# A change to a kernel

A Trainium2 kernel in raw Bass. Each change is traced through the code before it is run; then its result is given, and at the end why.

## The inputs

From the reference program:

~~~python
kernel_name = 'mk_lm_tower_d1_tok_ids256_r4_4ba8a2'
~~~

The reference program's inputs, by name, type and shape:

~~~text
x: int32 [4, 512]
fside_BS_continuous_positions: float32 [4, 512]
L0_tok_emb: float32 [64, 64]
L0_tok_locality_shapes: float32 [64, 4]
L0_tok_w1: float32 [128, 64, 7]
L0_tok_b1: float32 [128]
L0_tok_w2: float32 [64, 128, 5]
L0_tok_b2: float32 [64]
L0_tok_w3: float32 [1, 64, 3]
L0_tok_b3: float32 [1]
L0_tok_multiscale_widths: float32 [4]
L0_tok_scale_weights: float32 [4]
L0_attn_f_in_proj_w: float32 [256, 64]
L0_attn_f_in_proj_b: float32 [256]
L0_attn_f_x_proj_w: float32 [384, 128]
L0_attn_f_x_proj_b: float32 [384]
L0_attn_f_dt_bias: float32 [128]
L0_attn_f_A_log: float32 [128, 16]
L0_attn_f_D_skip: float32 [128]
L0_attn_f_out_proj_w: float32 [64, 128]
L0_attn_f_out_proj_b: float32 [64]
L0_attn_b_in_proj_w: float32 [256, 64]
L0_attn_b_in_proj_b: float32 [256]
L0_attn_b_x_proj_w: float32 [384, 128]
L0_attn_b_x_proj_b: float32 [384]
L0_attn_b_dt_bias: float32 [128]
L0_attn_b_A_log: float32 [128, 16]
L0_attn_b_D_skip: float32 [128]
L0_attn_b_out_proj_w: float32 [64, 128]
L0_attn_b_out_proj_b: float32 [64]
L0_attn_norm_w: float32 [64]
L0_attn_norm_b: float32 [64]
L0_attn_conv_w: float32 [64, 1, 3]
L0_attn_conv_b: float32 [64]
L0_ffn_attention_mask: float32 [8, 1, 1, 1024]
L0_ffn_wr: float32 [64, 1]
L0_ffn_br: float32 [1]
L0_ffn_w1: float32 [64, 256]
L0_ffn_b1: float32 [256]
L0_ffn_w2: float32 [256, 64]
L0_ffn_b2: float32 [64]
~~~

## The kernel

This version passes the check below. Parts that the changes do not touch are left out, as marked.

~~~python
from contextlib import ExitStack
import numpy as np
import concourse.bass as bass
from concourse import mybir
ALU = mybir.AluOpType
ACT = mybir.ActivationFunctionType
F32 = mybir.dt.float32
BF16 = mybir.dt.bfloat16
I32 = mybir.dt.int32
BATCH, SEQ, D = 4, 512, 64
VOCAB = 64
HID = 128
K1, K2, K3 = 7, 5, 3
KD = 3
SCALES = 4
ST = SEQ // 128
TILES = BATCH * ST
DI, HEADS, P_DIM, N_DIM = 128, 8, 16, 16
G = 4
PL = P_DIM // G
FF = 256
CAP = SEQ // 2 - 1
UNITS = 2 * BATCH
LN_EPS = 1e-5
ROUND = 1.5 * 2.0 ** 23
TWO_PI = 6.283185
RE = 6
RT = 6
RX = 5
EARLY = 18
SPLITS = 3
PAIRS = (K1 + 1) // 2
RC = 6
RD = 8
RS = 8
RH = 8
LEAD_DT, LEAD_DECAY, LEAD_DX = 3, 2, 2
LAG = 5
def columns(parts):
    at, out = 0, {}
    for name, n in parts:
        out[name] = (at, at + n)
        at += n
    return out, at
W128, W128_N = columns(
    [("tok_w1", PAIRS * HID), ("embloc", D + 4), ("tok_w2", K2 * D), ("tok_b1", 1), ("b3", 1), ("widths", SCALES), ("sw", SCALES), ("br", 1),
     ("ffn_w2", 2 * D), ("ffn_b1", 2)]
    + [(f"{d}_{n}", k) for d in "fb" for n, k in
       (("xp_dt", DI), ("xp_B", DI), ("xp_C", DI), ("in_bx", 1), ("in_bz", 1), ("xp_bdt", 1), ("dt_bias", 1),
        ("xp_bB", 1), ("xp_bC", 1), ("D_skip", 1), ("A_log", P_DIM), ("out_w", D))])
W64, W64_N = columns(
    [("w3", K3), ("b2", 1), ("norm_w", 1), ("norm_b", 1),
     ("conv_w", KD), ("conv_b", 1), ("ffn_w1", FF), ("wr", 128), ("ffn_b2", 1)]
    + [(f"{d}_{n}", k) for d in "fb" for n, k in (("in_wx", DI), ("in_wz", DI), ("out_b", 1))])
FIRST = PAIRS * HID + D + 4
C128, C128_N = columns(
    [("sel", PL * 128), ("ssum", PL * 32), ("tri", 128), ("place", TILES), ("eps", 1), ("one", 1), ("mean", D), ("centering", D),
     ("eye", D), ("vocab", 1)])
CG = 6
POST = 5
def make_plan():
    plan = {}
    def steps(v, u, s, *which):
        for k, n in which:
            at = (u + (s + k) // P_DIM, (s + k) % P_DIM) if 0 <= u < UNITS else (u, s + k)
            plan.setdefault(at, []).append((n, v))
    ln1 = ((0, "ln1_center"), (1, "ln1_square"), (2, "ln1_var"), (3, "ln1_rstd"), (4, "ln1_out"))
    front_in = ((0, "in_proj_x"), (1, "in_proj_z"))
    front = ((0, "silu"), (1, "x_proj_dt"), (2, "x_proj_B"), (2, "softplus_arg"), (3, "softplus_log"), (3, "x_proj_C"),
             (4, "C_out"), (3, "dt_log1p"), (3, "dt_out"), (4, "dtx_out"), (4, "dt_parts"), (5, "dtx_parts"))
    post_f = ((0, "gate"), (3, "out_proj"), (4, "ln2_square"), (5, "ln2_var"), (6, "ln2_rstd"), (7, "ln2_scale"),
              (10, "ln2_out"))
    post_b = ((0, "gate"), (3, "out_proj"), (4, "h2"), (7, "ln3_center"), (8, "ln3_square"), (9, "ln3_var"),
              (10, "ln3_rstd"), (10, "ln3_out"), (11, "residual"))
    ffn = ((0, "ffn_route"), (1, "ffn_route_copy"), (2, "ffn_col"), (3, "ffn_col_copy"), (4, "ffn_rank0"),
           (5, "ffn_rank1"), (6, "ffn_rank2"), (7, "ffn_rank3"), (8, "ffn_up"), (9, "ffn_gelu"), (11, "ffn_rank_sum"),
           (12, "ffn_mask"), (12, "ffn_down"), (13, "ffn_out"))
    last_post = ((0, "gate"), (1, "out_proj"), (2, "h2"), (3, "ln3_center"), (4, "ln3_square"), (5, "ln3_var"),
                 (6, "ln3_rstd"), (7, "ln3_out"), (8, "residual"), (9, "ffn_route"), (10, "ffn_route_copy"),
                 (11, "ffn_col"), (12, "ffn_col_copy"), *((12, f"ffn_rank{t}") for t in range(ST)), (14, "ffn_up"), (14, "ffn_gelu"),
                 (16, "ffn_rank_sum"), (16, "ffn_mask"), (17, "ffn_down"), (18, "ffn_out"))
    ffn_before = ((0, "ffn_route"), (1, "ffn_route_copy"), (2, "ffn_col"), (3, "ffn_col_copy"), *((4, f"ffn_rank{t}") for t in range(ST)),
                  (4, "ffn_up"), (5, "ffn_gelu"), (6, "ffn_rank_sum"), (7, "ffn_mask"), (7, "ffn_down"), (8, "ffn_out"))
    steps(0, -1, 0, *ln1)
    steps(0, -1, 5, *front_in)
    steps(0, -1, 7, *front)
    steps(1, -1, 11, *ln1)
    steps(1, 0, 0, *front_in)
    for v in range(UNITS):
        if v + 1 < UNITS:
            steps(v + 1, v, 0 if v else 2, *front)
        if v >= 1:
            steps(v - 1, v, POST, *(post_f if v - 1 < BATCH else post_b))
        if v + 2 < BATCH:
            steps(v + 2, v, 6, *ln1)
        if v < BATCH:
            steps(v, v, 11, (0, "conv"), (1, "conv_out"))
        if v == BATCH:
            steps(v, v, CG, (0, "conv_gelu"))
            for b in range(BATCH):
                steps(b, v + b, (CG + 3, 12, 5, 5)[b], (0, "conv_add"))
        if v - 2 >= BATCH:
            steps(v - 2, v, 3, *ffn)
        if v + 2 < UNITS:
            steps(v + 2, v, 14, *front_in)
    steps(UNITS - 1, UNITS, 0, *last_post)
    steps(UNITS - 2, UNITS, 0, *ffn_before)
    slots = [(-1, s) for s in range(EARLY)] + [(u, s) for u in range(UNITS) for s in range(P_DIM)]
    slots += [(UNITS, s) for s in range(32)]
    return plan, slots
PLAN, SLOTS = make_plan()
CORE_SLOTS = [slot for slot in SLOTS if slot[0] >= 0]
def run(kind, *tiles):
    return [(kind, t) for t in tiles]
TOKEN_ORDER = (
    run("hidden1", 0, 1) + run("amp_exponent", 0) + run("envelope", 0, 1) + run("hidden1", 2, 3) + run("wave", 0, 1)
# ... lines 117 to 121 left out
    + run("envelope", 12, 13) + run("wave", 12, 13) + run("envelope", 14, 15) + run("field_out", 2) + run("wave", 14, 15)
    + run("slot", *range(5, EARLY)) + run("field_out", 3))
SLOTS_PE = {5: range(0, 1), 7: range(1, 3), 8: range(3, 7), 13: range(7, 10), 14: range(10, 13), 15: range(13, EARLY)}
SLOTS_POOL = {8: range(0, 5), 14: range(5, EARLY)}
SLOTS_DVE = {15: range(0, EARLY)}
AMPS_AT = 6
def early(slots):
    return [step for s in slots for step in PLAN.get((-1, s), [])]
SHARED_FILLS = {"ln1_center": ["m1"], "ln1_var": ["v1"], "in_proj_x": ["xi"], "in_proj_z": ["z"], "x_proj_dt": ["dt"],
# ... lines 131 to 134 left out
def number_fills():
    out, k = {}, 0
    for slot in SLOTS:
        for name, v in PLAN.get(slot, []):
            for product in SHARED_FILLS.get(name, []):
                out[product, v] = k
                k += 1
    return out
FILL = number_fills()
def build(nc, ids, w64, w128, pos, const, out):
    with ExitStack() as ctx:
        def sb(name, shape, dt=F32):
            return ctx.enter_context(nc.sbuf_tensor(name, shape, dt))
        def sem(name):
            return ctx.enter_context(nc.semaphore(name))
        bank = [ctx.enter_context(nc.psum_tensor(f"bank{i}", [128, 512], F32)) for i in range(8)]
# ... lines 151 to 157 left out
        def w64c(name, k=None):
            a, b = W64[name]
            return w64_sb[:, a:b] if k is None else w64_sb[:, a + k:a + k + 1]
        def w128c(name, k=None):
            a, b = W128[name]
            return w128_sb[:, a:b] if k is None else w128_sb[:, a + k:a + k + 1]
        def constc(name):
            a, b = C128[name]
            return const_sb[:, a:b]
        tok_w2 = w128c("tok_w2").rearrange("c (k o) -> c k o", k=K2)
        sel = constc("sel").rearrange("r (l n) -> r l n", l=PL)
        ssum = constc("ssum").rearrange("r (l n) -> r l n", l=PL)
        mean64 = constc("mean")[0:D, :]
        centering = constc("centering")[0:D, :]
        hot = sb("hot", [128, BATCH, SEQ + K1 - 1], BF16)
        first = w128_sb[:, 0:FIRST]
        first_rest = sb("first_rest", [128, 2, FIRST])
        first_split = sb("first_split", [128, SPLITS, FIRST], BF16)
        loc = sb("loc", [128, TILES, D + 4])
        center = sb("center", [128, TILES])
# ... lines 178 to 192 left out
        amps = sb("amps", [128, TILES, SCALES, D])
        hid1 = sb("hid1", [HID, BATCH, SEQ + K2 - 1])
        hid2 = amps[0:D, :, :, :].rearrange("p j s e -> p (j s e)")[:, 0:BATCH * (SEQ + K3 - 1)].rearrange(
            "p (b t) -> p b t", b=BATCH)
        xd = sb("xd", [128, RX, SEQ])
        nearest = sb("nearest", [128, SCALES, SEQ])
        turn = sb("turn", [128, RT, SCALES, SEQ])
        env = sb("env", [128, RE, SCALES, SEQ])
        h1 = sb("h1", [D, BATCH, SEQ])
        xn = sb("xn", [D, BATCH, SEQ + 2])
        y1n = ids_sb[0:D, :, :].bitcast(F32)
        s_load = [sem(f"s_load{i}") for i in range(6)]
        s_hot = sem("s_hot")
        s_first = sem("s_first")
        s_firsthi = sem("s_firsthi")
        s_pad = sem("s_pad")
        s_gather = sem("s_gather")
        s_ampexp = sem("s_ampexp")
        s_param = sem("s_param")
        s_wgt = sem("s_wgt")
        s_conv1 = sem("s_conv1")
        s_hid1 = sem("s_hid1")
        s_conv2 = sem("s_conv2")
        s_hid2 = sem("s_hid2")
        s_conv3 = sem("s_conv3")
        s_negb3 = sem("s_negb3")
        s_ctxexp = sem("s_ctxexp")
        s_amps = sem("s_amps")
        s_xd = sem("s_xd")
        s_square = sem("s_square")
        s_turned = sem("s_turned")
        s_turn = sem("s_turn")
        s_env = sem("s_env")
        s_sin = sem("s_sin")
        s_wave = sem("s_wave")
        s_last_wave = sem("s_last_wave")
        s_field = sem("s_field")
        s_fielddone = sem("s_fielddone")
        s_h1 = sem("s_h1")
        s_dve = sem("s_dve")
        s_act = sem("s_act")
        s_fill = [sem("s_fill0"), sem("s_fill1")]
        s_evac = [sem("s_evac0"), sem("s_evac1")]
        def filled(eng, product, v):
            eng.wait_ge(s_fill[FILL[product, v] % 2], FILL[product, v] // 2 + 1)
        def evacuated(eng, product, v):
            eng.wait_ge(s_evac[FILL[product, v] % 2], FILL[product, v] // 2 + 1)
        names = ("rstd1 xn sp_arg sp_abs sp_parts dt dtx rest rest2 gate rstd2 sc2 y1n cgelu h1c rstd3 xn3 hx "
                 "rankbits out bias A sel diag outbc outwc").split()
        S = {n: sem("s_" + n) for n in names}
        s_stack = [sem(f"s_stack{g}") for g in range(G)]
        s_outdma = [sem("s_outdma0"), sem("s_outdma1")]
        s_dtrep = sem("s_dtrep")
        s_dxrep = sem("s_dxrep")
        s_decay = sem("s_decay")
        s_drive = sem("s_drive")
        s_state = sem("s_state")
        s_hc = sem("s_hc")
        s_ysum = sem("s_ysum")
        arena = [turn[:, i, :, :].rearrange("p s t -> p (s t)") for i in range(RT)]
        arena += [env[:, i, :, :].rearrange("p s t -> p (s t)") for i in range(RE)]
        def cut(i, rows=128):
            return arena[i][0:rows, :].rearrange("p (a t) -> p a t", t=SEQ)
        xi, sp2 = cut(RT + RE - 2)[:, 0:3], cut(RT + RE - 2)[:, 3:4]
        zs, gated = cut(RT + RE - 1)[:, 0:3], cut(RT + RE - 1)[:, 3:4]
        dt, dtx, rest = (cut(RT - 2)[:, i:i + n] for i, n in ((0, 1), (1, 1), (2, 2)))
        sp = cut(RT - 1)[:, 0:3]
        hot_f = hot[:, :, :].rearrange("p b t -> p (b t)").bitcast(F32)
        ln1_x, ln1_sq, ln1_r = hot_f[0:D, 0:SEQ], hot_f[0:D, SEQ:2 * SEQ], first_split[0:D, :, :].rearrange("p i n -> p (i n)").bitcast(F32)[:, 0:SEQ]
        Bt, Ct = hid1[:, 0:2, 0:SEQ], hid1[:, 2:4, 0:SEQ]
        rest2 = first_rest[:, :, 0:SEQ]
        stack = amps[:, :, :, :].rearrange("p j s e -> p (j s e)").rearrange("p (q g t) -> p q g t", q=2, g=G)
        stack_hi = amps[:, :, :, :].rearrange("p j s e -> p (j s e)").bitcast(BF16).rearrange(
            "p (q g t w) -> p q g t w", q=2, g=G, w=2)[:, :, :, :, 1]
        pool_ = [cut(i)[:, k, :] for i in (*range(RT - 2), *range(RT, RT + RE - 2)) for k in range(4)]
        hacc = cut(RT + RE - 3, D)
        pool_ = pool_[:-4]
        ln_a, ln_b = (cut(RT + RE - 4, D)[:, 2 * i:2 * i + 2] for i in range(2))
        pool_ = pool_[:-4] + [nearest[:, i, :] for i in range(4)] + [xd[:, i, :] for i in range(RX)]
        decay, drive, state, hc = ([pool_.pop(0) for _ in range(n)] for n in (RD, RC, RS, RH))
        wrow = pos_sb[:, 0:1, :]
        bits = [hot[:, t, 0:SEQ] for t in range(ST)]
        tie = sb("tie", [128, ST, 128], BF16)
        ones_bf = sb("ones_bf", [128, D], BF16)
        wcol = sb("wcol", [128, ST])
        ffh = pos_sb[:, 1:3, :]
        ffin = hacc[:, 0:2, :]
        mask = hacc[:, 2, :]
        sel_bf = sb("sel_bf", [128, PL, 128], BF16)
        out_wc = sb("out_wc", [128, D])
        out_wsum = sb("out_wsum", [128, 1])
        out_bc = sb("out_bc", [D, 1])
        diag = sb("diag", [D, KD, D])
        neg_A = sb("neg_A", [128, 2, P_DIM])
        dt_b = sb("dt_b", [128, 2])
        block = ctx.enter_context(nc.Block())
        @block.sync
        def _(sp_):
            sp_.dma_start(first, w128[:, 0:FIRST]).then_inc(s_load[5], 16)
            sp_.dma_start(const_sb[:, :], const).then_inc(s_load[3], 16)
            sp_.dma_start(ids_sb[:, :, :], ids).then_inc(s_load[0], 16)
            sp_.dma_start(w128_sb[:, FIRST:], w128[:, FIRST:]).then_inc(s_load[2], 16)
            sp_.dma_start(w64_sb[:, :], w64).then_inc(s_load[1], 16)
            sp_.dma_start(pos_sb[:, :, :], pos).then_inc(s_load[4], 16)
            sources = (cut(RT - 2)[:, 0:2], cut(RT - 2)[:, 2:4], rest2)
            sp_.wait_ge(s_field, TILES)
            for v in range(UNITS):
                sp_.wait_ge(S["rest2"], 2 * v + 2)
                for g in range(G):
                    if v >= 1:
                        sp_.wait_ge(s_dtrep, P_DIM * (v - 1) + PL * (g + 1))
                        sp_.wait_ge(s_dxrep, P_DIM * (v - 1) + PL * (g + 1))
                    for j, source in enumerate(sources):
                        sp_.dma_start(stack[32 * j:32 * j + 32, :, g, :], source[32 * g:32 * g + 32, :, :])\
                           .then_inc(s_stack[g], 16)
            for b in range(BATCH):
                sp_.wait_ge(S["out"], b + 1)
                sp_.dma_start(out[:, b, :], ffin[:, b % 2, :]).then_inc(s_outdma[b % 2], 16)
            for i in range(2):
                sp_.wait_ge(s_outdma[i], 16 * BATCH // 2)
        @block.tensor
        def _(pe):
            mm = nc.tensor.matmul
            pe.wait_ge(s_first, 1)
            for j in range(TILES):
                b, t = divmod(j, ST)
                pe.wait_ge(s_hot, 2 * b + 2)
                for i in range(SPLITS):
                    last = mm(gathered[j // 6][:, (j % 6) * (D + 4):(j % 6 + 1) * (D + 4)],
                              hot[0:VOCAB, b, K1 // 2 + t * 128:K1 // 2 + (t + 1) * 128],
                              first_split[0:VOCAB, i, PAIRS * HID:], start=i == 0, stop=i == SPLITS - 1)
                last.then_inc(s_gather, 1)
            pe.wait_ge(s_pad, 1)
            def conv1(b):
                for k in range(PAIRS):
                    for i in range(SPLITS):
                        last = mm(conv_ps[b][:, :], first_split[:, i, k * HID:(k + 1) * HID], hot[:, b, 2 * k:2 * k + SEQ],
                                  start=k == 0 and i == 0, stop=k == PAIRS - 1 and i == SPLITS - 1)
                last.then_inc(s_conv1, 1)
            def conv2(b):
                pe.wait_ge(s_hid1, b + 1)
                for k in range(K2):
                    last = mm(conv_ps[b][0:D, :], tok_w2[:, k, :], hid1[:, b, k:k + SEQ], start=k == 0, stop=k == K2 - 1)
                last.then_inc(s_conv2, 1)
            def conv3(b):
                if b == 0:
                    pe.wait_ge(s_load[1], 16)
                    pe.wait_ge(s_load[3], 16)
                    mm(ctx_logit[0:D, TILES:TILES + 1], centering, w64c("f_out_b"), start=True, stop=True)
                pe.wait_ge(s_hid2, b + 1)
                for t in range(ST):
                    for k in range(K3):
                        last = mm(ctx_logit[:, b * ST + t:b * ST + t + 1],
                                  hid2[:, b, t * 128 + k:t * 128 + k + 128], w64c("w3", k),
                                  start=k == 0, stop=k == K3 - 1)
                last.then_inc(s_conv3, 1)
# ... lines 349 to 351 left out
            def fill(product, v, rows, pairs):
                k = FILL[product, v]
                if k >= 2:
                    pe.wait_ge(s_evac[k % 2], k // 2)
                for i, (lhsT, rhs) in enumerate(pairs):
                    last = mm(shared[k % 2][0:rows, 0:rhs.shape[-1]], lhsT, rhs, start=i == 0, stop=i == len(pairs) - 1)
                last.then_inc(s_fill[k % 2], 1)
            def small(name, v):
                d, b = divmod(v, BATCH)
                D_ = "fb"[d]
                if name == "ln1_center":
                    pe.wait_ge(s_h1, b + 1)
                    fill("m1", v, D, [(centering, h1[:, b, :])])
                elif name == "conv":
                    pe.wait_ge(S["diag"], 1)
                    fill("cv", v, D, [(diag[:, k, :], xn[:, b, k:k + SEQ]) for k in range(KD)])
                elif name == "ln1_var":
                    evacuated(pe, "m1", v)
                    fill("v1", v, D, [(mean64, ln1_sq)])
                elif name in ("in_proj_x", "in_proj_z"):
                    if d == 0:
                        pe.wait_ge(S["xn"], b + 1)
                        x = xn[:, b, 1:SEQ + 1]
                    else:
                        pe.wait_ge(S["y1n"], b + 1)
                        x = y1n[:, b, :]
                    if name == "in_proj_x":
                        fill("xi", v, 128, [(w64c(D_ + "_in_wx"), x)])
                    else:
                        fill("z", v, 128, [(w64c(D_ + "_in_wz"), x)])
                elif name == "x_proj_dt":
                    evacuated(pe, "xi", v)
                    fill("dt", v, 128, [(w128c(D_ + "_xp_dt"), xi[:, v % 3, :])])
                elif name == "x_proj_B":
# ... lines 386 to 410 left out
                elif name == "ffn_rank_sum":
                    pe.wait_ge(S["rankbits"], ST * (b + 1))
                    k = FILL["rank", v]
                    pe.wait_ge(s_evac[k % 2], k // 2)
# ... lines 415 to 427 left out
            def replicate(q, c):
                v, p = divmod(c, P_DIM)
                g, l = divmod(p, PL)
                rep, made, used = ((dt_rep, s_dtrep, s_decay), (dx_rep, s_dxrep, s_drive))[q]
                if l == 0:
                    pe.wait_ge(s_stack[g], 16 * SPLITS * (v + 1))
                    if v == 0:
                        pe.wait_ge(S["sel"], g + 2)
                if c >= 2:
                    pe.wait_ge(used, c - 1)
                mm(rep[c % 2][:, :], sel_bf[:, l, :], stack_hi[:, q, g, :], start=True, stop=True).then_inc(made, 1)
            def sum_n(c):
                v, p = divmod(c, P_DIM)
                g, l = divmod(p, PL)
                if p == 0 and v >= 2:
                    pe.wait_ge(S["gate"], v - 1)
                pe.wait_ge(s_hc, c + 1)
                mm(y_ps[v % 2][32 * g:32 * g + 32, :], ssum[:, l, :], hc[c % RH], start=l == 0, stop=l == PL - 1,
                   tile_position=(0, 32 * g)).then_inc(s_ysum, 1)
# ... lines 447 to 483 left out
        def _(ve):
            v_ = nc.vector
            chain = [0]
            def link(ins):
                chain[0] += 1
                ins.then_inc(s_dve, 1)
                ve.wait_ge(s_dve, chain[0])
# ... lines 491 to 519 left out
            def over_scales(a):
                return a.unsqueeze(2).to_broadcast([128, TILES, SCALES])
            def over_tiles(a):
                return a.unsqueeze(1).to_broadcast([128, TILES, SCALES])
# ... lines 524 to 531 left out
            def later_constants():
                v_.tensor_scalar(neg_b3[:, :], w128c("b3"), -1.0, None, ALU.mult).then_inc(s_negb3, 1)
                for d in range(2):
                    last = v_.tensor_tensor(dt_b[:, d:d + 1], w128c("fb"[d] + "_xp_bdt"), w128c("fb"[d] + "_dt_bias"), ALU.add)
                last.then_inc(S["bias"], 1)
                v_.memset(sel_bf[SPLITS * 32:128, :, :], 0.0)
                v_.tensor_copy(sel_bf[0:SPLITS * 32, :, :], sel[0:SPLITS * 32, :, :]).then_inc(S["sel"], 1)
                ve.wait_ge(s_load[1], 16)
                link(v_.tensor_reduce(out_wsum[:, :], w128c("f_out_w"), mybir.AxisListType.X, ALU.add))
                link(v_.tensor_scalar(out_wsum[:, :], out_wsum[:, :], -1.0 / D, None, ALU.mult))
                v_.tensor_scalar(out_wc[:, :], w128c("f_out_w"), out_wsum[:, :], None, ALU.add).then_inc(S["outwc"], 1)
                for k in range(KD):
                    last = v_.tensor_scalar(diag[:, k, :], constc("eye")[0:D, :], w64c("conv_w", k), None, ALU.mult)
                last.then_inc(S["diag"], 1)
            def amplitudes():
                link(v_.tensor_tensor(sw2[:, :], w128c("sw"), w128c("sw"), ALU.mult))
                ve.wait_ge(s_ampexp, 1)
                link(v_.tensor_scalar(amp_den[:, :], amp_exp[:, :], 1.0, None, ALU.add))
                link(v_.reciprocal(amp_scale[:, :], amp_den[:, :]))
                link(v_.tensor_tensor(scale_w[:, :, :], over_scales(amp_scale[:, :]), over_tiles(sw2[:, :]), ALU.mult))
                ve.wait_ge(s_ctxexp, 1)
                link(v_.tensor_scalar(ctx_den[:, :], ctx_exp[:, :], 1.0, None, ALU.add))
                link(v_.reciprocal(ctx_sig[:, :], ctx_den[:, :]))
                link(v_.tensor_tensor(ctx_w[:, :, :], over_scales(ctx_sig[:, :]), scale_w[:, :, :], ALU.mult))
# ... lines 556 to 559 left out
            def read(product, v):
                k = FILL[product, v]
                filled(ve, product, v)
                return shared[k % 2], s_evac[k % 2]
            def small(name, v):
                d, b = divmod(v, BATCH)
                D_ = "fb"[d]
                if name == "dt_log1p":
# ... lines 568 to 570 left out
                    ve.wait_ge(S["sp_abs"], v + 1)
                    link(v_.tensor_scalar(sp2[:, 0, :], sp[:, 0, :], 1.0, -1.0, ALU.add, ALU.add))
                    link(v_.tensor_tensor(sp2[:, 0, :], sp2[:, 0, :], sp[:, 0, :], ALU.subtract))
                elif name == "dt_out":
# ... lines 575 to 579 left out
                    link(v_.tensor_tensor(sp2[:, 0, :], sp[:, 2, :], sp2[:, 0, :], ALU.subtract))
                    v_.tensor_tensor(dt[:, 0, :], sp2[:, 0, :], sp[:, 1, :], ALU.add).then_inc(S["dt"], 1)
                elif name == "dtx_out":
                    ve.wait_ge(S["dt"], v + 1)
                    v_.tensor_tensor(dtx[:, 0, :], dt[:, 0, :], xi[:, v % 3, :], ALU.mult).then_inc(S["dtx"], 1)
                elif name == "gate":
# ... lines 586 to 588 left out
                    link(v_.scalar_tensor_tensor(gated[:, 0, :], xi[:, v % 3, :], w128c(D_ + "_D_skip"), y_ps[v % 2][:, :],
                                                 ALU.mult, ALU.add))
                    v_.tensor_tensor(gated[:, 0, :], gated[:, 0, :], zs[:, v % 3, :], ALU.mult).then_inc(S["gate"], 1)
                elif name == "ln2_scale":
# ... lines 593 to 595 left out
                elif name == "h2":
                    ps, ev = read("o", v)
                    ve.wait_ge(S["h1c"], b + 1)
                    v_.scalar_tensor_tensor(h1[:, b, :], ps[0:D, ::-1], w64c("b_out_b"), h1[:, b, :], ALU.add, ALU.add)\
                        .then_inc(ev, 1)
                elif name == "ln3_out":
# ... lines 602 to 610 left out
                elif name[:-1] == "ffn_rank":
                    t = int(name[-1])
                    if t == 0:
                        evacuated(ve, "w", v)
                        evacuated(ve, "wc", v)
                    here = slice(t * 128, (t + 1) * 128)
                    v_.tensor_scalar(bits[t][:, 0:(t + 1) * 128], wrow[:, 0, 0:(t + 1) * 128], wcol[:, t:t + 1], None, ALU.is_lt)
                    if t + 1 < ST:
                        v_.tensor_scalar(bits[t][:, (t + 1) * 128:], wrow[:, 0, (t + 1) * 128:], wcol[:, t:t + 1], None, ALU.is_le)
                    last = v_.scalar_tensor_tensor(tie[:, t, :], wrow[:, 0, here], wcol[:, t:t + 1], constc("tri"),
                                                   ALU.is_equal, ALU.mult)
                    last.then_inc(S["rankbits"], 1)
                elif name == "ffn_out":
                    ps, ev = read("y", v)
                    if b >= 2:
                        ve.wait_ge(s_outdma[b % 2], 16 * (b // 2))
                    evacuated(ve, "rank", v)
                    v_.scalar_tensor_tensor(ffin[:, b % 2, :], ps[0:D, :], w64c("ffn_b2"), mask[:, :], ALU.add, ALU.mult)\
                        .then_inc(ev, 1)
            def drive_step(c):
                v = c // P_DIM
                if c % P_DIM == 0:
                    evacuated(ve, "B", v)
                ve.wait_ge(s_dxrep, c + 1)
                v_.tensor_tensor(drive[c % RC], dx_rep[c % 2][:, :], Bt[:, v % 2, :], ALU.mult).then_inc(s_drive, 1)
            def scan_step(c):
                ve.wait_ge(s_decay, c + 1)
                ve.wait_ge(s_drive, c + 1)
                if c >= RS:
                    ve.wait_ge(s_hc, c - RS + 1)
                v_.tensor_tensor_scan(state[c % RS], decay[c % RD], drive[c % RC], 0.0,
                                      ALU.mult, ALU.add).then_inc(s_state, 1)
            ve.wait_ge(s_load[4], 16)
            def distance(j):
                if j >= RX:
                    ve.wait_ge(s_env, j - RX + 1)
                v_.tensor_scalar(xd[:, j % RX, :], pos_sb[:, j // ST, :], center[:, j:j + 1], None, ALU.subtract).then_inc(s_xd, 1)
            for j in range(TILES):
                if j == 0:
                    distance(0)
                if j >= 1:
                    ve.wait_ge(s_turn, j)
                if j >= RT:
                    ve.wait_ge(s_wave, j - RT + 1)
                ve.wait_ge(s_xd, j + 1)
                for s in range(SCALES):
                    last = v_.tensor_scalar(turn[:, j % RT, s, :], xd[:, j % RX, :], inv_w[:, j, s:s + 1], phase[:, j:j + 1],
                                            ALU.mult, ALU.add)
                last.then_inc(s_turned, 1)
                if j + 1 < TILES:
                    distance(j + 1)
                ve.wait_ge(s_turned, j + 1)
                v_.tensor_tensor(xd[:, j % RX, :], xd[:, j % RX, :], xd[:, j % RX, :], ALU.mult).then_inc(s_square, 1)
                link(v_.tensor_scalar(nearest[:, :, :], turn[:, j % RT, :, :], ROUND, -ROUND, ALU.add, ALU.add))
                v_.tensor_tensor(turn[:, j % RT, :, :], turn[:, j % RT, :, :], nearest[:, :, :], ALU.subtract).then_inc(s_turn, 1)
                if j == 2:
                    later_constants()
                if j == AMPS_AT:
                    amplitudes()
                if j == TILES - 1:
                    ve.wait_ge(s_env, TILES)
                    ve.wait_ge(s_sin, TILES)
                    v_.tensor_tensor(env[:, j % RE, :, :], env[:, j % RE, :, :], turn[:, j % RT, :, :], ALU.mult)\
                        .then_inc(s_last_wave, 1)
                for name, v in early(SLOTS_DVE.get(j, ())):
                    small(name, v)
            ve.wait_ge(s_field, TILES)
            for tile in decay:
                last = v_.memset(tile[:, 0:1], 0.0)
            last.then_inc(S["A"], 1)
            for g in range(G):
                v_.memset(stack[SPLITS * 32:128, :, g, :], 0.0).then_inc(S["sel"], 1)
            for u, s in CORE_SLOTS:
                for name, v in PLAN.get((u, s), []):
                    small(name, v)
                if 0 <= u < UNITS:
                    c = u * P_DIM + s
                    if c == 0:
                        for k in range(LEAD_DX):
                            drive_step(k)
                    if c + LEAD_DX < UNITS * P_DIM:
                        drive_step(c + LEAD_DX)
                    scan_step(c)
        @block.scalar
        def _(ac):
            act = nc.scalar.activation
            chain = [0]
            def link(ins):
                chain[0] += 1
                ins.then_inc(s_act, 1)
                ac.wait_ge(s_act, chain[0])
# ... lines 702 to 704 left out
            def hidden1(b):
                ac.wait_ge(s_conv1, b + 1)
                act(hid1[:, b, 2:2 + SEQ], conv_ps[b][:, :], ACT.Gelu, bias=w128c("tok_b1")).then_inc(s_hid1, 1)
            def hidden2(b):
                ac.wait_ge(s_conv2, b + 1)
                act(hid2[:, b, 1:1 + SEQ], conv_ps[b][0:D, :], ACT.Gelu, bias=w64c("b2")).then_inc(s_hid2, 1)
            def envelope(j):
                ac.wait_ge(s_square, j + 1)
                if j >= RE:
                    ac.wait_ge(s_field, j - RE + 1)
                for s in range(SCALES):
                    last = act(env[:, j % RE, s, :], xd[:, j % RX, :], ACT.Exp, scale=neg_half[:, j, s:s + 1])
                last.then_inc(s_env, 1)
            def wave(j):
                ac.wait_ge(s_turn, j + 1)
                act(turn[:, j % RT, :, :], turn[:, j % RT, :, :], ACT.Sin, scale=TWO_PI).then_inc(s_sin, 1)
            def field_out(b):
                ac.wait_ge(s_field, ST * (b + 1))
                act(h1[:, b, :], field_ps[b % 2][0:D, :], ACT.Copy).then_inc(s_h1, 1)
            def read(product, v):
                k = FILL[product, v]
                filled(ac, product, v)
                return shared[k % 2], s_evac[k % 2]
            def rstd(product, v, out_):
                ps, ev = read(product, v)
                act(out_, ps[0:D, :], ACT.Ln, bias=constc("eps")[0:D, :]).then_inc(ev, 1)
                evacuated(ac, product, v)
            def small(name, v):
                d, b = divmod(v, BATCH)
                D_ = "fb"[d]
# ... lines 735 to 743 left out
                elif name == "silu":
                    if v == 0:
                        ac.wait_ge(s_field, ST * (BATCH - 1))
                    if v >= 3:
                        ac.wait_ge(S["gate"], v - 2)
                    for product, bias, to in (("xi", "_in_bx", xi), ("z", "_in_bz", zs)):
                        ps, ev = read(product, v)
                        act(to[:, v % 3, :], ps[:, :], ACT.Silu, bias=w128c(D_ + bias)).then_inc(ev, 1)
                    nc.scalar.preload_act_table_set("natural_log_exp_and_others")
                elif name == "softplus_arg":
# ... lines 754 to 756 left out
                    if v:
                        ac.wait_ge(S["dt"], v)
                    act(sp[:, 0, :], ps[:, :], ACT.Abs, bias=dt_b[:, d:d + 1]).then_inc(S["sp_arg"], 1)
                    act(sp[:, 1, :], ps[:, :], ACT.Relu, bias=dt_b[:, d:d + 1]).then_inc(ev, 1)
                elif name == "softplus_log":
                    ac.wait_ge(S["sp_arg"], v + 1)
                    act(sp[:, 0, :], sp[:, 0, :], ACT.Exp, scale=-1.0).then_inc(S["sp_abs"], 1)
                    ac.wait_ge(S["sp_abs"], v + 1)
                    act(sp[:, 2, :], sp[:, 0, :], ACT.Ln, bias=constc("one")).then_inc(S["sp_parts"], 1)
                    ps, ev = read("B", v)
                    if v >= 2:
                        ac.wait_ge(s_drive, P_DIM * (v - 1))
                    act(Bt[:, v % 2, :], ps[:, :], ACT.Identity, bias=w128c(D_ + "_xp_bB")).then_inc(ev, 1)
                elif name == "C_out":
                    ps, ev = read("C", v)
                    if v >= 2:
                        ac.wait_ge(s_hc, P_DIM * (v - 1))
                    act(Ct[:, v % 2, :], ps[:, :], ACT.Identity, bias=w128c(D_ + "_xp_bC")).then_inc(ev, 1)
                elif name == "conv_out":
                    ps, ev = read("cv", v)
                    act(hacc[:, b, :], ps[0:D, :], ACT.Copy).then_inc(ev, 1)
                elif name == "ln2_square":
                    ps, ev = read("o", v)
                    if b:
                        ac.wait_ge(S["sc2"], b)
                    act(ln_a[:, 0, :], ps[0:D, :], ACT.Identity, bias=out_bc[:, :])
                    act(ln_b[:, 0, :], ps[0:D, :], ACT.Square, bias=out_bc[:, :]).then_inc(ev, 1)
                elif name == "ln2_rstd":
                    rstd("v2", v, ln_b[:, 1, :])
                    act(ln_b[:, 1, :], ln_b[:, 1, :], ACT.Exp, scale=-0.5).then_inc(S["rstd2"], 1)
                elif name == "ln2_out":
                    ac.wait_ge(S["sc2"], b + 1)
                    act(y1n[:, b, ::-1], ln_b[:, 0, :], ACT.Identity, bias=w64c("norm_b")).then_inc(S["y1n"], 1)
                elif name == "ln3_square":
                    ps, ev = read("m3", v)
# ... lines 792 to 800 left out
                elif name == "ffn_route_copy":
                    ps, ev = read("w", v)
                    if b:
                        evacuated(ac, "rank", v - 1)
                    act(wrow[:, 0, :], ps[:, :], ACT.Identity, bias=w128c("br")).then_inc(ev, 1)
                elif name == "conv_gelu":
                    evacuated(ac, "cv", BATCH - 1)
                    act(hacc[:, :, :], hacc[:, :, :], ACT.Gelu, bias=w64c("conv_b")).then_inc(S["cgelu"], 1)
                    nc.scalar.preload_act_table_set("natural_log_exp_and_others")
                elif name == "ffn_gelu":
                    if b:
                        filled(ac, "y", v - 1)
                    for i in range(2):
                        ps, ev = read(f"up{i}", v)
                        act(ffh[:, i, :], ps[:, :], ACT.Gelu_apprx_tanh, bias=w128c("ffn_b1", i)).then_inc(ev, 1)
                    nc.scalar.preload_act_table_set("natural_log_exp_and_others")
            def decay_step(c):
                d, p = c // P_DIM // BATCH, c % P_DIM
                ac.wait_ge(s_dtrep, c + 1)
                if c >= RD:
                    ac.wait_ge(s_state, c - RD + 1)
                act(decay[c % RD][:, 1:], dt_rep[c % 2][:, 1:], ACT.Exp, scale=neg_A[:, d, p:p + 1]).then_inc(s_decay, 1)
            def context(_):
                ac.wait_ge(s_conv3, BATCH)
                ac.wait_ge(s_negb3, 1)
                act(ctx_exp[:, :], ctx_logit[:, 0:TILES], ACT.Exp, bias=neg_b3[:, :], scale=-1.0).then_inc(s_ctxexp, 1)
                act(out_bc[:, :], ctx_logit[0:D, TILES:TILES + 1], ACT.Copy).then_inc(S["outbc"], 1)
                for d in range(2):
                    last = act(neg_A[:, d, :], w128c("fb"[d] + "_A_log"), ACT.Exp)
                link(last)
                link(act(neg_A[:, :, :], neg_A[:, :, :], ACT.Copy, scale=-1.0))
            def amp_exponent(_):
                ac.wait_ge(s_param, 1)
                act(amp_exp[:, :], loc[:, :, D + 2], ACT.Exp, scale=-1.0).then_inc(s_ampexp, 1)
            def slot(s):
                for name, v in early([s]):
                    small(name, v)
            ac.wait_ge(s_load[1], 16)
            jobs = {"hidden1": hidden1, "hidden2": hidden2, "envelope": envelope, "wave": wave, "context": context, "amp_exponent": amp_exponent,
                    "field_out": field_out, "slot": slot}
            for kind, t in TOKEN_ORDER:
                jobs[kind](t)
            ac.wait_ge(S["A"], 1)
            ac.wait_ge(S["bias"], 1)
            for u, s in CORE_SLOTS:
                for name, v in PLAN.get((u, s), []):
                    small(name, v)
                if 0 <= u < UNITS:
                    c = u * P_DIM + s
                    if c == 0:
                        for k in range(LEAD_DECAY):
                            decay_step(k)
                    if c + LEAD_DECAY < UNITS * P_DIM:
                        decay_step(c + LEAD_DECAY)
        @block.gpsimd
        def _(po):
            tt = nc.gpsimd.tensor_tensor
            def small(name, v):
# ... lines 859 to 861 left out
                    tt(xn[:, b, 1:SEQ + 1], ln1_x, ln1_r, ALU.mult).then_inc(S["xn"], 1)
                elif name in ("dt_parts", "dtx_parts"):
                    q = int(name == "dtx_parts")
                    po.wait_ge(S["dtx" if q else "dt"], v + 1)
                    upper = cut(RT - 2)[:, q, :].bitcast(BF16).rearrange("p (t w) -> p t w", w=2)[:, :, 1]
                    tt(rest[:, q, :], cut(RT - 2)[:, q, :], upper, ALU.subtract).then_inc(S["rest"], 1)
                    po.wait_ge(S["rest"], 2 * v + q + 1)
                    upper = rest[:, q, :].bitcast(BF16).rearrange("p (t w) -> p t w", w=2)[:, :, 1]
                    tt(rest2[:, q, :], rest[:, q, :], upper, ALU.subtract).then_inc(S["rest2"], 1)
                elif name == "conv_add":
                    po.wait_ge(S["cgelu"], 1)
                    tt(h1[:, v, :], h1[:, v, :], hacc[:, v, :], ALU.add).then_inc(S["h1c"], 1)
                elif name == "residual":
                    po.wait_ge(S["xn3"], b + 1)
                    tt(h1[:, b, :], h1[:, b, :], xn[:, b, 1:SEQ + 1], ALU.add).then_inc(S["hx"], 1)
                elif name == "ffn_out":
                    evacuated(po, "y", v)
                    po.wait_ge(S["hx"], b + 1)
                    tt(ffin[:, b % 2, :], ffin[:, b % 2, :], h1[:, b, :], ALU.add).then_inc(S["out"], 1)
            def read_out(c):
                v = c // P_DIM
                if c % P_DIM == 0:
                    evacuated(po, "C", v)
                po.wait_ge(s_state, c + 1)
                if c >= RH:
                    po.wait_ge(s_ysum, c - RH + 1)
                tt(hc[c % RH], state[c % RS], Ct[:, v % 2, :], ALU.mult).then_inc(s_hc, 1)
            for j in range(TILES - 1):
                po.wait_ge(s_env, j + 1)
                po.wait_ge(s_sin, j + 1)
                tt(env[:, j % RE, :, :], env[:, j % RE, :, :], turn[:, j % RT, :, :], ALU.mult).then_inc(s_wave, 1)
                for name, v in early(SLOTS_POOL.get(j, ())):
                    small(name, v)
            for u, s in CORE_SLOTS:
                for name, v in PLAN.get((u, s), []):
                    small(name, v)
                if 0 <= u < UNITS:
                    read_out(u * P_DIM + s)
def constants():
    c = {}
    r = np.arange(128)
    h_r, l_r = r % 32 // PL, r % PL
    c["sel"] = ((l_r[:, None, None] == np.arange(PL)[None, :, None])
                & (h_r[:, None, None] == (r // N_DIM)[None, None, :])).reshape(128, -1)
    q = np.arange(32)
# ... lines 907 to 910 left out
    c["place"] = np.tile(line.reshape(ST, 128).T, (1, BATCH))
# ... lines 912 to 921 left out
def kernel(**inputs):
# ... lines 923 to 926 left out
    def row(a, p=128):
        return np.broadcast_to(a.reshape(1, -1), (p, a.size))
    w1 = np.zeros((2, VOCAB, PAIRS, HID), np.float32)
    for k in range(K1):
        w1[k % 2, :, k // 2, :] = x["L0_tok_w1"][:, :, k].T
    embloc = np.zeros((128, D + 4), np.float32)
    embloc[:VOCAB] = np.concatenate([x["L0_tok_emb"], x["L0_tok_locality_shapes"]], 1)
    p128 = {
        "tok_w1": w1.reshape(128, -1), "embloc": embloc,
        "tok_w2": x["L0_tok_w2"].transpose(1, 2, 0).reshape(HID, -1), "tok_b1": x["L0_tok_b1"][:, None],
        "b3": row(x["L0_tok_b3"]), "widths": row(x["L0_tok_multiscale_widths"]), "sw": row(x["L0_tok_scale_weights"]),
        "br": row(x["L0_ffn_br"]),
# ... lines 939 to 960 left out
    def side_by_side(parts, places):
        return np.ascontiguousarray(np.concatenate([parts[n] for n in places], 1))
# ... lines 963 to 969 left out
    args = [nc.dram_tensor(n, a.shape, mybir.dt.from_np(a.dtype), kind="ExternalInput").ap() for n, a in arrays.items()]
    out = nc.dram_tensor("out", (D, BATCH, SEQ), F32, kind="ExternalOutput").ap()
# ... lines 972 to 975 left out
~~~

## The check

Each version is built for the chip and then run in the instruction-level simulator with its race detector on. The run must end, and the outputs must be finite and agree with the reference within bounds. A version can fail by a data race, a semaphore race, a deadlock, NaN or inf, wrong values, a read of memory that it has not written, or a refusal by the build. The simulator fills memory that was never written with NaN and refuses most reads of bytes that still belong to an earlier tile.

## Change 1, to the kernel above

~~~diff
--- before.py
+++ after.py
@@ -27,9 +27,10 @@
 RE = 6
 RT = 6
 RX = 5
-EARLY = 18
+EARLY = 16
 SPLITS = 3
 PAIRS = (K1 + 1) // 2
+FIRST = PAIRS * HID + D + 4
 RC = 6
 RD = 8
 RS = 8
@@ -52,12 +53,9 @@
     [("w3", K3), ("b2", 1), ("norm_w", 1), ("norm_b", 1),
      ("conv_w", KD), ("conv_b", 1), ("ffn_w1", FF), ("wr", 128), ("ffn_b2", 1)]
     + [(f"{d}_{n}", k) for d in "fb" for n, k in (("in_wx", DI), ("in_wz", DI), ("out_b", 1))])
-FIRST = PAIRS * HID + D + 4
 C128, C128_N = columns(
     [("sel", PL * 128), ("ssum", PL * 32), ("tri", 128), ("place", TILES), ("eps", 1), ("one", 1), ("mean", D), ("centering", D),
      ("eye", D), ("vocab", 1)])
-CG = 6
-POST = 5
 def make_plan():
     plan = {}
     def steps(v, u, s, *which):
@@ -90,15 +88,15 @@
         if v + 1 < UNITS:
             steps(v + 1, v, 0 if v else 2, *front)
         if v >= 1:
-            steps(v - 1, v, POST, *(post_f if v - 1 < BATCH else post_b))
+            steps(v - 1, v, LAG, *(post_f if v - 1 < BATCH else post_b))
         if v + 2 < BATCH:
             steps(v + 2, v, 6, *ln1)
         if v < BATCH:
             steps(v, v, 11, (0, "conv"), (1, "conv_out"))
         if v == BATCH:
-            steps(v, v, CG, (0, "conv_gelu"))
+            steps(v, v, 6, (0, "conv_gelu"))
             for b in range(BATCH):
-                steps(b, v + b, (CG + 3, 12, 5, 5)[b], (0, "conv_add"))
+                steps(b, v + b, (9, 12, 5, 5)[b], (0, "conv_add"))
         if v - 2 >= BATCH:
             steps(v - 2, v, 3, *ffn)
         if v + 2 < UNITS:
@@ -209,7 +207,6 @@
         s_gather = sem("s_gather")
         s_ampexp = sem("s_ampexp")
         s_param = sem("s_param")
-        s_wgt = sem("s_wgt")
         s_conv1 = sem("s_conv1")
         s_hid1 = sem("s_hid1")
         s_conv2 = sem("s_conv2")
@@ -227,7 +224,6 @@
         s_wave = sem("s_wave")
         s_last_wave = sem("s_last_wave")
         s_field = sem("s_field")
-        s_fielddone = sem("s_fielddone")
         s_h1 = sem("s_h1")
         s_dve = sem("s_dve")
         s_act = sem("s_act")
@@ -238,7 +234,7 @@
         def evacuated(eng, product, v):
             eng.wait_ge(s_evac[FILL[product, v] % 2], FILL[product, v] // 2 + 1)
         names = ("rstd1 xn sp_arg sp_abs sp_parts dt dtx rest rest2 gate rstd2 sc2 y1n cgelu h1c rstd3 xn3 hx "
-                 "rankbits out bias A sel diag outbc outwc").split()
+                 "rankbits out last_out bias column0 sel diag outbc outwc").split()
         S = {n: sem("s_" + n) for n in names}
         s_stack = [sem(f"s_stack{g}") for g in range(G)]
         s_outdma = [sem("s_outdma0"), sem("s_outdma1")]
@@ -264,12 +260,12 @@
         stack = amps[:, :, :, :].rearrange("p j s e -> p (j s e)").rearrange("p (q g t) -> p q g t", q=2, g=G)
         stack_hi = amps[:, :, :, :].rearrange("p j s e -> p (j s e)").bitcast(BF16).rearrange(
             "p (q g t w) -> p q g t w", q=2, g=G, w=2)[:, :, :, :, 1]
-        pool_ = [cut(i)[:, k, :] for i in (*range(RT - 2), *range(RT, RT + RE - 2)) for k in range(4)]
+        spare = [cut(i)[:, k, :] for i in (*range(RT - 2), *range(RT, RT + RE - 2)) for k in range(4)]
         hacc = cut(RT + RE - 3, D)
-        pool_ = pool_[:-4]
+        spare = spare[:-4]
         ln_a, ln_b = (cut(RT + RE - 4, D)[:, 2 * i:2 * i + 2] for i in range(2))
-        pool_ = pool_[:-4] + [nearest[:, i, :] for i in range(4)] + [xd[:, i, :] for i in range(RX)]
-        decay, drive, state, hc = ([pool_.pop(0) for _ in range(n)] for n in (RD, RC, RS, RH))
+        spare = spare[:-4] + [nearest[:, i, :] for i in range(4)] + [xd[:, i, :] for i in range(RX)]
+        decay, drive, state, hc = ([spare.pop(0) for _ in range(n)] for n in (RD, RC, RS, RH))
         wrow = pos_sb[:, 0:1, :]
         bits = [hot[:, t, 0:SEQ] for t in range(ST)]
         tie = sb("tie", [128, ST, 128], BF16)
@@ -306,7 +302,10 @@
                         sp_.dma_start(stack[32 * j:32 * j + 32, :, g, :], source[32 * g:32 * g + 32, :, :])\
                            .then_inc(s_stack[g], 16)
             for b in range(BATCH):
-                sp_.wait_ge(S["out"], b + 1)
+                if b < BATCH - 1:
+                    sp_.wait_ge(S["out"], b + 1)
+                else:
+                    sp_.wait_ge(S["last_out"], 1)
                 sp_.dma_start(out[:, b, :], ffin[:, b % 2, :]).then_inc(s_outdma[b % 2], 16)
             for i in range(2):
                 sp_.wait_ge(s_outdma[i], 16 * BATCH // 2)
@@ -627,6 +626,10 @@
                     evacuated(ve, "rank", v)
                     v_.scalar_tensor_tensor(ffin[:, b % 2, :], ps[0:D, :], w64c("ffn_b2"), mask[:, :], ALU.add, ALU.mult)\
                         .then_inc(ev, 1)
+                    if v == UNITS - 1:
+                        evacuated(ve, "y", v)
+                        ve.wait_ge(S["hx"], b + 1)
+                        v_.tensor_tensor(ffin[:, b % 2, :], ffin[:, b % 2, :], h1[:, b, :], ALU.add).then_inc(S["last_out"], 1)
             def drive_step(c):
                 v = c // P_DIM
                 if c % P_DIM == 0:
@@ -677,7 +680,7 @@
             ve.wait_ge(s_field, TILES)
             for tile in decay:
                 last = v_.memset(tile[:, 0:1], 0.0)
-            last.then_inc(S["A"], 1)
+            last.then_inc(S["column0"], 1)
             for g in range(G):
                 v_.memset(stack[SPLITS * 32:128, :, g, :], 0.0).then_inc(S["sel"], 1)
             for u, s in CORE_SLOTS:
@@ -840,7 +843,7 @@
                     "field_out": field_out, "slot": slot}
             for kind, t in TOKEN_ORDER:
                 jobs[kind](t)
-            ac.wait_ge(S["A"], 1)
+            ac.wait_ge(S["column0"], 1)
             ac.wait_ge(S["bias"], 1)
             for u, s in CORE_SLOTS:
                 for name, v in PLAN.get((u, s), []):
@@ -874,7 +877,7 @@
                 elif name == "residual":
                     po.wait_ge(S["xn3"], b + 1)
                     tt(h1[:, b, :], h1[:, b, :], xn[:, b, 1:SEQ + 1], ALU.add).then_inc(S["hx"], 1)
-                elif name == "ffn_out":
+                elif name == "ffn_out" and v < UNITS - 1:
                     evacuated(po, "y", v)
                     po.wait_ge(S["hx"], b + 1)
                     tt(ffin[:, b % 2, :], ffin[:, b % 2, :], h1[:, b, :], ALU.add).then_inc(S["out"], 1)
~~~

### Trace

1. The diff, hunk by hunk.
- `EARLY` goes from 18 to 16. It is used in `SLOTS_PE`, `SLOTS_POOL`, `SLOTS_DVE`, `TOKEN_ORDER` and `SLOTS`, and through `SLOTS` in the `FILL` numbers.
- `FIRST` moves up beside `PAIRS`. `CG` and `POST` are deleted and their uses become 6, 9 and `LAG`.
- Semaphores `s_wgt` and `s_fielddone` are deleted. `A` becomes `column0`, and `last_out` is new.
- `pool_` becomes `spare`, the list behind `decay`, `drive`, `state`, `hc`.
- Sync waits on `S["last_out"]` for b = 3 and on `S["out"]` for b = 0 to 2.
- Vector `ffn_out` gains a second instruction for v = 7 over `ffin[:, 1, :]` and `h1[:, 3, :]`. GpSimd `ffn_out` skips v = 7.

2. Does any early step lie in slot 16 or 17? For u = -1, `steps` takes the branch `(u, s + k)` with no wrap. `ln1` for v = 0 fills slots 0 to 4. `front_in` fills 5 and 6. `front` starts at 7 with k up to 5, so 7 to 12. `steps(1, -1, 11, *ln1)` fills 11 to 15. The highest used slot is 15, and `range(16)` ends at 15. `SLOTS_PE[15]` becomes 13 to 15, `SLOTS_POOL[14]` 5 to 15, `SLOTS_DVE[15]` 0 to 15, and the scalar queue runs `slot` 5 to 15. The two slots dropped were empty on every engine.

3. Do the fill numbers shift? `number_fills` increments k only for names found in `PLAN.get(slot, [])`. Slots (-1,16) and (-1,17) give an empty list, so each `FILL[product, v]` keeps its value and parity, provided the plan itself is unchanged.

4. Is the plan unchanged? `LAG = 5` stands among the module constants before `make_plan` and equals the old `POST = 5`. `steps(v, v, 6, ...)` equals the old `CG = 6`, and `(9, 12, 5, 5)` equals `(CG + 3, 12, 5, 5)`. `FIRST = PAIRS * HID + D + 4` now sits after `HID`, `D` and `PAIRS` are all bound, and its value is 4 * 128 + 68 = 580 as before. The plan is identical.

5. Do deleted names remain in use? In the printed code `s_wgt` and `s_fielddone` occur only at their creation. `S["A"]` occurs at one increment (Vector, after the column-0 memsets) and one wait (Scalar), and both become `S["column0"]`, count 1 against 1. Each `pool_` line in the printed code is rewritten, the slicing `[:-4]` twice and the pops in order (8, 6, 8, 8) are the same, so the tiles keep their addresses. `amplitudes`, `constants`, `kernel` and `small` are partly left out; nothing is assumed of them. Semaphores fall by two and rise by one, so no limit is approached.

6. Which instances of `ffn_out` exist, and in which order? `ffn` runs for v = 4 at u = 6 (slot 3 + 13 = 16, which wraps to (7,0)) and for v = 5 at (8,0). `ffn_before` places v = 6 at (8,8), and `last_post` places v = 7 at (8,18). The outputs follow b = 0, 1, 2, 3. GpSimd now handles v = 4, 5, 6 and raises `S["out"]` to 3. Sync waits for 1, 2, 3 and then for `last_out` 1. No printed wait asks `S["out"]` for 4.

7. Vector, v = 7, b = 3, first instruction. It waits on `filled` for y, then `ve.wait_ge(s_outdma[1], 16)`, then `evacuated(ve, "rank", v)`. The value 16 on `s_outdma[1]` means the b = 1 store out of `ffin[:, 1, :]` is complete. The b = 3 store is the only other incrementer of that semaphore and it is issued after `last_out`, so it cannot help to fill the count. The overwrite of `ffin[:, 1, :]` is ordered.

8. Is the second instruction's read of `ffin[:, 1, :]` ordered after the first one's write? The Trainium skill's VectorE page warns that the drain does not make a same-engine read-after-write safe and that a semaphore does. Here the first ends with `.then_inc(ev, 1)`, and `evacuated(ve, "y", v)` waits on `s_evac[k % 2]` at `k // 2 + 1`. Could that count be met by some other increment? `fill` holds fill k until `s_evac[k % 2]` is at `k // 2`, so all earlier evacuations of that parity are already in before y is filled. The Vector increment is the one that brings it to `k // 2 + 1`. Nothing later on that parity can come before it, because fill k + 2 would need that same value. The wait names exactly the first instruction's completion.

9. Is `h1[:, 3, :]` complete? Its last writer is GpSimd `residual` for v = 7, which increments `S["hx"]`. The four `residual` steps come for v = 4 at (5 + wrap), then 5, 6, 7, in GpSimd queue order, so the fourth increment belongs to v = 7. Are the increments possibly out of order across the eight cores? Each is attached to its instruction, and an instruction completes when all eight cores are done. Each `residual` also waits on `S["xn3"]` at b + 1, and long stretches of waited work lie between them. `ve.wait_ge(S["hx"], 4)` therefore demands all four, whichever came last. This closes on the full count.

10. Does anyone touch the operands afterwards? GpSimd no longer touches `ffin[:, 1, :]` for v = 7. GpSimd's (8,8) add for v = 6 uses `ffin[:, 0, :]` and `h1[:, 2, :]`, disjoint columns from the Vector's slices. The b = 2 store reads `ffin[:, 0, :]`, also disjoint. `mask` is `hacc[:, 2, :]`, read only by the first instruction. Slot (8,18) is the last, so no later step writes them.

11. Is there a wait cycle? Vector at (8,18) waits for GpSimd's `residual` at (8,8), which needs `xn3` 4, raised for v = 7 at (8,7) by `ln3_out`. That lies earlier in the Vector queue. GpSimd `ffn_out` for v = 6 waits on y evacuated by Vector at (8,8), also earlier. `s_outdma[1]` 16 needs `S["out"]` 2, from GpSimd v = 5 at (8,0). Sync issues b = 2 after `S["out"]` 3 and b = 3 after `last_out`. Each of these edges points backwards in the slot order or, within (8,8), from GpSimd to Vector, so none closes a loop.

12. Are the operands legal? The new `tensor_tensor` takes `ffin[:, 1, :]` and `h1[:, 3, :]`, both fp32, [64, 512] in SBUF, both from partition 0, so the quadrant hazard does not arise. Output and first input are the same bytes, elementwise with equal indices. `tensor_tensor` has no two-port mode, so that page's caution about overlapping operands does not bite.

13. Is the final store ordered and the value right? `last_out` is attached to the add itself, and sync waits for 1 before `sp_.dma_start(out[:, 3, :], ffin[:, 1, :])`. The sum is the same add as before, on another engine. The end waits `16 * BATCH // 2` = 32 are reached by two stores on each parity.

14. Weighing. The slot cut, the moved constants and the renames change nothing that runs. The riskiest new access is the Vector's in-place read of `ffin[:, 1, :]`, closed by `evacuated(ve, "y", v)`, with `ve.wait_ge(S["hx"], b + 1)` closing the `h1` read. What remains is a use of a deleted name in a left-out line. The forecast is that the version passes.

Verdict before the run: it passes the check (chance of passing: 95 in 100).

### Result

The version passed the check.

## Why change 1 passed

A near version failed with a semaphore race:

~~~text
SemaphoreRace: DVE (I-3030) increments semaphore 158:s_out from 3 to 4 and is not ordered after SP (I-224)'s wait for it >= 3, which can be met by Pool (I-4402) (incremented it to 3) and also by this update: on hardware the wait may pass after either.
~~~

From that version to this one (the hunks that bear on the fault; 7 others are left out):

~~~diff
--- before.py
+++ after.py
@@ -237,5 +235,5 @@
             eng.wait_ge(s_evac[FILL[product, v] % 2], FILL[product, v] // 2 + 1)
         names = ("rstd1 xn sp_arg sp_abs sp_parts dt dtx rest rest2 gate rstd2 sc2 y1n cgelu h1c rstd3 xn3 hx "
-                 "rankbits out bias A sel diag outbc outwc").split()
+                 "rankbits out last_out bias column0 sel diag outbc outwc").split()
         S = {n: sem("s_" + n) for n in names}
         s_stack = [sem(f"s_stack{g}") for g in range(G)]
@@ -305,5 +303,8 @@
                            .then_inc(s_stack[g], 16)
             for b in range(BATCH):
-                sp_.wait_ge(S["out"], b + 1)
+                if b < BATCH - 1:
+                    sp_.wait_ge(S["out"], b + 1)
+                else:
+                    sp_.wait_ge(S["last_out"], 1)
                 sp_.dma_start(out[:, b, :], ffin[:, b % 2, :]).then_inc(s_outdma[b % 2], 16)
             for i in range(2):
@@ -629,5 +630,5 @@
                         evacuated(ve, "y", v)
                         ve.wait_ge(S["hx"], b + 1)
-                        v_.tensor_tensor(ffin[:, b % 2, :], ffin[:, b % 2, :], h1[:, b, :], ALU.add).then_inc(S["out"], 1)
+                        v_.tensor_tensor(ffin[:, b % 2, :], ffin[:, b % 2, :], h1[:, b, :], ALU.add).then_inc(S["last_out"], 1)
             def drive_step(c):
                 v = c // P_DIM
~~~

The new Vector add for v = 7 finishes a store on a different engine from the adds for v = 4, 5 and 6. The easiest break is in how it signals Sync.

`ve.wait_ge(S["hx"], b + 1)` demands GpSimd's `residual` for v = 7. In the plan `last_post` is added before `ffn_before`, so at slot (8,8) that residual precedes GpSimd's `ffn_out` for v = 6. The wait therefore does not cover GpSimd's third output increment. The `s_outdma[1]` wait reaches Sync's queue only as far as the b = 1 store, before its wait for 3, and the y evacuation is the Vector's own increment. Nothing orders the Vector after Sync's wait for 3.

In the near version both engines incremented `S["out"]`. The message shows it: DVE takes `s_out` from 3 to 4, unordered with SP's wait for >= 3, which Pool's increment or this one can meet. If the Vector's came first, Sync could store b = 2 from `ffin[:, 0, :]` before its add (not run).

Here the Vector increments `S["last_out"]`, and Sync waits for it only at b = 3. `S["out"]` has GpSimd as its only printed incrementer. The rule behind the message is that an increment which can meet a wait in place of one that the wait counts must be ordered after that wait or after the increments that it counts. The data side holds through `evacuated(ve, "y", v)` and the `hx` wait.

On a chip. No chip run of this version is shown, and a pass in the simulator leaves that open.

The trace in hindsight. The forecast was right. Step 6 decided it with its counts: three GpSimd increments of `S["out"]`, then `last_out` 1. It never asked what a shared semaphore would allow, and step 14 ranked the in-place read of `ffin[:, 1, :]` as the riskiest access, so the signal to Sync was closed by count rather than by ordering.

Step 9 is false in "long stretches of waited work lie between them": between `residual` for v = 6 at (8,0) and v = 7 at (8,8), the printed GpSimd steps hold just one instruction, `ffn_out` for v = 5. Its conclusion stands on the full count of four.

Steps 5 and 11 rest partly on left-out lines: uses of deleted names, and the `xn3` increment. The pass settles the doubt about deleted names in the simulator build.

To carry over. When the last of several instructions feeding one counting semaphore moves to another engine, check whether its increment can meet a wait meant for an earlier one; unless it is ordered after that wait or after the increments that the wait counts, a separate semaphore keeps the signals apart.
